# A change to a kernel

A Trainium2 kernel in Tile for eight cores. Each change is traced through the code before it is run; then its result is given, and at the end why.

## The inputs

From the reference program:

~~~python
kernel_name = 'mk_seq_postln_d1_jaxref_r4_82b53e'
~~~

The reference program's inputs, by name, type and shape, before any split over the cores:

~~~text
L0_attn_x: bfloat16 [1, 4096, 256]
L0_attn_Wq: bfloat16 [256, 256]
L0_attn_bq: bfloat16 [256]
L0_attn_Wk: bfloat16 [256, 256]
L0_attn_bk: bfloat16 [256]
L0_attn_Wv: bfloat16 [256, 256]
L0_attn_bv: bfloat16 [256]
L0_attn_Wo: bfloat16 [256, 256]
L0_ffn_w1_w: bfloat16 [1024, 256]
L0_ffn_w1_s: bfloat16 [1024]
L0_ffn_w2_w: bfloat16 [1024, 256]
L0_ffn_w2_s: bfloat16 [1024]
L0_ffn_h1_w: bfloat16 [1024, 1024]
L0_ffn_h1_s: bfloat16 [1024]
L0_ffn_h2_w: bfloat16 [1024, 1024]
L0_ffn_h2_s: bfloat16 [1024]
L0_ffn_w3_w: bfloat16 [256, 1024]
L0_ffn_w3_s: bfloat16 [256]
~~~

## The kernel

This version passes the check below.

~~~python
import numpy as np
import ml_dtypes
import concourse.bass as bass
import concourse.tile as tile
from concourse import mybir
ACT = mybir.ActivationFunctionType
ALU = mybir.AluOpType
BF = mybir.dt.bfloat16
F32 = mybir.dt.float32
S, D, HID = 4096, 256, 1024
GROUPS = [list(range(8))]
EPS = 1e-5
LOG2E = 1.4426950408889634
QSCALE = 128.0 * LOG2E / 16.0
KAPPA = 0.3390
GC = (128.0 * KAPPA) ** 0.5 / 128.0
ND0, ND = 4, 13
YBIAS = 127.0 * 128.0 - 128.0 * KAPPA / 4.0
def input_shard_spec():
    ax = ("core_a", "core_b", "hbm")
    return {
        "L0_attn_Wq": (ax, None),
        "L0_attn_bq": (ax,),
        "L0_attn_Wk": (ax, None),
        "L0_attn_bk": (ax,),
        "L0_attn_Wv": (ax, None),
        "L0_attn_bv": (ax,),
    }
def _consts():
    hd = 16
    exps = -np.arange(0, hd, 2)[: hd // 2].astype(np.float32) / hd
    freqs = (np.float32(10000.0) ** exps).astype(np.float32)
    ang = np.arange(S, dtype=np.float32)[:, None] * freqs[None, :]
    cos, sin = np.cos(ang).T, np.sin(ang).T
    cs = np.zeros((128, S), np.float32)
    for r in range(64):
        i, odd = (r % 16) // 2, r % 2
        cs[r] = cos[i]
        cs[64 + r] = sin[i] if odd else -sin[i]
    selq = np.zeros((128, 128), np.float32)
    selk = np.zeros((128, 2, 32), np.float32)
    comb = np.zeros((128, 2, 17), np.float32)
    for c in range(32):
        for g in range(4):
            selq[c, 32 * g + c] = 1
            selq[64 + c, 32 * g + c] = 1
        h = c // 16
        selk[32 + c, h, c] = 1
        selk[96 + c, h, c] = 1
    for h in range(2):
        for p in range(2):
            for d in range(17):
                comb[32 * (2 * h + p) + d, h, d] = 1
    ident = np.eye(128, dtype=np.float32)
    tab = np.concatenate([selq, selk.reshape(128, 64), comb.reshape(128, 34), ident], axis=1)
    b = ml_dtypes.bfloat16
    return cs.astype(b), tab.astype(b)
def kernel(tc: tile.TileContext, ins: dict, outs: list) -> None:
    nc = tc.nc
    out = outs[0]
    x = ins["L0_attn_x"]
    cs_np, tab_np = _consts()
    cs_d = nc.inline_tensor(cs_np, name="rope_cs")
    tab_d = nc.inline_tensor(tab_np, name="sel_tab")
    pid = nc.sync.partition_id()
    from contextlib import ExitStack
    es = ExitStack()
    cp = es.enter_context(tc.sbuf_pool(name="const", bufs=1))
    wk = es.enter_context(tc.sbuf_pool(name="work", bufs=2))
    pp = es.enter_context(tc.sbuf_pool(name="pp", bufs=6))
    pd_y = es.enter_context(tc.sbuf_pool(name="pd_y", bufs=4))
    pd_t = es.enter_context(tc.sbuf_pool(name="pd_t", bufs=2))
    ps_s = es.enter_context(tc.psum_pool(name="ps_s", bufs=2))
    ps_o = es.enter_context(tc.psum_pool(name="ps_o", bufs=1))
    ps_y = es.enter_context(tc.psum_pool(name="ps_y", bufs=1))
    def sb(shape, dt, name):
        return cp.tile(shape, dt, name=name)
    tab = sb([128, 354], BF, "tab")
    cs = sb([128, S], BF, "cs")
    xT = sb([128, 2, S], BF, "xT")
    wall = sb([128, 256], BF, "wall")
    wv_n = sb([32, 256], BF, "wv_n")
    bqk = sb([128, 1], BF, "bqk")
    bvb = sb([128, 32], BF, "bvb")
    wo_n = sb([128, 2, 256], BF, "wo_n")
    w1T = sb([128, 2, HID], BF, "w1T")
    w2T = sb([128, 2, HID], BF, "w2T")
    h1T = sb([128, 8, HID], BF, "h1T")
    h2T = sb([128, 8, HID], BF, "h2T")
    w3T = sb([128, 8, D], BF, "w3T")
    s_b = sb([128, 4, 8], BF, "s_b")
    s3_b = sb([128, D], BF, "s3_b")
    xown = sb([128, 4, D], BF, "xown")
    nc.scalar.preload_act_table_set("natural_log_exp_and_others")
    xr = x[0, :, :]
    for lo, hi in ((0, 512), (512, 1024), (1024, 2048), (2048, 3072), (3072, 4096)):
        last_x = nc.sync.dma_start_transpose(out=xT[:, :, lo:hi], in_=xr[lo:hi, :])
    wqd, wkd = ins["L0_attn_Wq"], ins["L0_attn_Wk"]
    bqd, bkd = ins["L0_attn_bq"], ins["L0_attn_bk"]
    def col(ap):
        return ap.rearrange("(p o) -> p o", o=1)
    nc.gpsimd.dma_start(out=tab[:], in_=tab_d[:, :])
    nc.scalar.dma_start(out=wall[0:32, :], in_=wqd[:, :])
    nc.scalar.dma_start(out=wall[32:64, :], in_=wkd[:, :])
    for q, wd in ((0, wqd), (1, wkd)):
        for e in range(2):
            (nc.gpsimd, nc.scalar)[q].dma_start(out=wall[64 + 32 * q + e:96 + 32 * q:2, :], in_=wd[1 - e::2, :])
    for c in range(2):
        nc.scalar.dma_start(out=cs[:, c * 512:(c + 1) * 512], in_=cs_d[:, c * 512:(c + 1) * 512])
    nc.gpsimd.dma_start(out=bqk[0:32, :], in_=col(bqd[:]))
    nc.gpsimd.dma_start(out=bqk[32:64, :], in_=col(bkd[:]))
    for q, bd in ((0, bqd), (1, bkd)):
        for e in range(2):
            nc.gpsimd.dma_start(out=bqk[64 + 32 * q + e:96 + 32 * q:2, :], in_=col(bd[1 - e::2]))
    nc.gpsimd.dma_start(out=wv_n[:], in_=ins["L0_attn_Wv"][:, :])
    nc.gpsimd.dma_start(out=bvb[:], in_=ins["L0_attn_bv"][:].rearrange("(o p) -> o p", o=1).to_broadcast([128, 32]))
    for c in range(1, 4):
        nc.scalar.dma_start(out=cs[:, c * 1024:(c + 1) * 1024], in_=cs_d[:, c * 1024:(c + 1) * 1024])
    late = [nc.sync.dma_start(out=xown[:], in_=xr[bass.ds(pid * 512, 512), :].rearrange("(t p) d -> p t d", p=128))]
    late.append(nc.gpsimd.dma_start(out=wo_n[:], in_=ins["L0_attn_Wo"][:, :].rearrange("(t p) i -> p t i", p=128)))
    for i, n in enumerate(["w1_s", "w2_s", "h1_s", "h2_s"]):
        late.append(nc.gpsimd.dma_start(out=s_b[:, i, :], in_=ins["L0_ffn_" + n][:].rearrange("(t p) -> p t", p=128)))
    late.append(nc.gpsimd.dma_start(
        out=s3_b[:], in_=ins["L0_ffn_w3_s"][:].rearrange("(o p) -> o p", o=1).to_broadcast([128, D])))
    for dst, n in ((w1T, "w1"), (w2T, "w2"), (h1T, "h1"), (h2T, "h2"), (w3T, "w3")):
        late.append(nc.sync.dma_start_transpose(out=dst[:], in_=ins[f"L0_ffn_{n}_w"][:, :]))
    for i in late:
        tc.add_manual_dep(i.ins, last_x.ins.name,
                          mybir.DependencyInfo(mybir.DependencyClass.Sync, mybir.DependencyReason.DATA), reason="after x")
    selq = tab[:, 0:128]
    selk = tab[:, 128:192].rearrange("p (h c) -> p h c", h=2)
    comb = tab[:, 192:226]
    ident = tab[:, 226:354]
    lw = sb([128, 2, 128], BF, "lw")
    wvT = sb([128, 2, 32], BF, "wvT")
    pw0 = ps_y.tile([128, 1024], BF, name="pw0", tag="Y")
    for dc in range(2):
        nc.tensor.transpose(pw0[:, dc * 128:(dc + 1) * 128], wall[:, dc * 128:(dc + 1) * 128], ident)
    nc.vector.tensor_copy(lw[:].rearrange("p a b -> p (a b)"), pw0[:, 0:256])
    pw1 = ps_o.tile([128, 1024], BF, name="pw1", tag="O")
    for dc in range(2):
        nc.tensor.transpose(pw1[:, dc * 32:(dc + 1) * 32], wv_n[:, dc * 128:(dc + 1) * 128], ident[0:32, 0:32])
    nc.vector.tensor_copy(wvT[:].rearrange("p a b -> p (a b)"), pw1[:, 0:64])
    bqkf = sb([128, 1], F32, "bqkf")
    nc.vector.tensor_copy(bqkf[:], bqk[:])
    va = sb([128, 32, 2, 32], BF, "va")
    nc.gpsimd.memset(va[:], 0.0)
    nc.gpsimd.memset(va[:, :, :, 16:17], 1.0)
    sf = sb([128, 4, 8], F32, "sf")
    nc.gpsimd.tensor_copy(sf[:], s_b[:])
    epst = sb([128, 1], F32, "epst")
    nc.vector.memset(epst[:], EPS)
    Q = sb([128, 8, 2, 256], BF, "Q")
    KZ = sb([128, 2, 1024], BF, "KZ")
    Qf = Q[:].rearrange("p a b c -> p (a b c)")
    m1s = [sb([128, 512], BF, f"m1_{c}") for c in range(8)]
    def cols(c):
        return slice(c * 512, (c + 1) * 512)
    def qk_proj(c, ps):
        for dc in range(2):
            nc.tensor.matmul(ps, lw[:, dc, :], xT[:, dc, cols(c)], start=dc == 0, stop=dc == 1)
        nc.vector.scalar_tensor_tensor(out=m1s[c][:], in0=ps, scalar=bqkf[:, 0:1], in1=cs[:, cols(c)],
                                       op0=ALU.add, op1=ALU.mult)
    def v_mm(c, ps):
        for j in range(4):
            t = slice(c * 512 + j * 128, c * 512 + (j + 1) * 128)
            for dc in range(2):
                nc.tensor.matmul(ps[:, j * 32:(j + 1) * 32], xT[:, dc, t], wvT[:, dc, :],
                                 start=dc == 0, stop=dc == 1)
    def k_mm(c, ps):
        for j in range(4):
            for h in range(2):
                nc.tensor.matmul(ps[32 * j:32 * j + 32, h * 128:(h + 1) * 128], selk[:, h, :],
                                 m1s[c][:, j * 128:(j + 1) * 128], start=True, stop=True)
    def k_out(c, ps):
        nc.vector.tensor_copy(KZ[:, :, c * 128:(c + 1) * 128], ps.rearrange("p (h k) -> p h k", h=2))
    def v_out(c, ps):
        nc.vector.tensor_tensor(
            out=va[:, 4 * c:4 * c + 4, :, 0:16],
            in0=ps.rearrange("p (j h d) -> p j h d", j=4, h=2),
            in1=bvb[:].rearrange("p (o h d) -> p o h d", o=1, h=2).to_broadcast([128, 4, 2, 16]),
            op=ALU.add)
    def y_tile(name):
        return ps_y.tile([128, 512], F32, name=name, tag="Y")
    woT = sb([128, 2, 256], BF, "woT")
    send = [sb([32, 8, 256], BF, f"send{s}") for s in range(2)]
    attnT = [sb([128, 2, 256], BF, f"attnT{s}") for s in range(2)]
    def tiles(key, nd, lo):
        seq = [(key, i, j, h) for i in range(8)
               for (j, h) in ((0, 0), (1, 1), (2, 0), (3, 1), (1, 0), (0, 1), (3, 0), (2, 1))]
        cand = [u for u in seq if u[1] >= lo]
        dd = [cand[(2 * k + 1) * len(cand) // (2 * nd)] for k in range(nd)]
        return [u for u in seq if u not in dd], dd
    keys = [(s, n) for s in range(2) for n in range(4)]
    a_list, d_list = [], []
    for ci, key in enumerate(keys):
        aa, dd = tiles(key, ND0 if ci == 0 else ND, 5 if ci == 0 else 0)
        a_list += aa
        d_list += dd
    def qk(dst, u):
        (s, n), i, j, h = u
        nc.tensor.matmul(dst, KZ[32 * j:32 * j + 32, h, i * 128:(i + 1) * 128],
                         Q[32 * j:32 * j + 32, 2 * n:2 * n + 2, s, :], start=True, stop=True)
    st = {"ci": 0, "o": None, "cnt": [0, 0], "y": None, "yu": []}
    ready = []
    deferred = []
    jobs = []
    def d_psum(pd, u):
        I16 = mybir.dt.int16
        if st["y"] is None:
            st["y"] = pd_y.tile([128, 2, 512], I16, name="yt")
            st["yu"] = []
        b = len(st["yu"])
        nc.vector.tensor_scalar(out=st["y"][:, b, :], in0=pd[:], scalar1=YBIAS, scalar2=0.0,
                                op0=ALU.add, op1=ALU.max)
        st["yu"].append(u)
        if b == 1:
            d_close()
    def d_close():
        I16 = mybir.dt.int16
        us = st["yu"]
        w = len(us)
        yt = st["y"][:, 0:w, :]
        st["y"] = None
        ht = pd_t.tile([128, 2, 512], I16, name="ht")[:, 0:w, :]
        gt = pd_t.tile([128, 2, 512], BF, name="gt")[:, 0:w, :]
        zt = pd_t.tile([128, 2, 512], BF, name="zt")[:, 0:w, :]
        pt = pd_y.tile([128, 2, 512], I16, name="ptd")
        def first(r):
            nc.vector.tensor_scalar(out=ht, in0=yt, scalar1=127, scalar2=None, op0=ALU.bitwise_and)
            nc.vector.tensor_scalar(out=gt, in0=ht, scalar1=-64.0, scalar2=GC, op0=ALU.add, op1=ALU.mult)
        def second(r):
            nc.vector.tensor_tensor(out=zt, in0=gt, in1=gt, op=ALU.mult)
            nc.vector.tensor_tensor(out=pt[:, 0:w, :], in0=yt, in1=zt, op=ALU.add)
            for b, u in enumerate(us):
                ready.append((r + 2, u, pt[:, b, :].bitcast(BF)))
        deferred.extend([first, second])
    def finish_job(key, osb):
        s, n = key
        pc = y_tile("pc")
        for q in range(4):
            nc.tensor.matmul(pc[:, q * 34:(q + 1) * 34], osb[:, q * 128:(q + 1) * 128], comb, start=True, stop=True)
        pcv = pc[:, 0:136].rearrange("p (q h e) -> p q h e", q=4, h=2)
        rc = wk.tile([128, 4, 2, 1], F32, name="rc")
        nc.vector.reciprocal(rc[:], pcv[:, :, :, 16:17])
        at = wk.tile([128, 4, 2, 16], BF, name="at")
        nc.vector.tensor_tensor(out=at[:], in0=pcv[:, :, :, 0:16], in1=rc[:].to_broadcast([128, 4, 2, 16]), op=ALU.mult)
        yield
        ptr = ps_y.tile([128, 512], BF, name="ptr", tag="Y")
        for q in range(4):
            nc.tensor.transpose(ptr[0:32, q * 128:(q + 1) * 128], at[:, q, :, :].rearrange("p h d -> p (h d)"), ident)
        nc.vector.tensor_copy(send[s][:, 2 * n:2 * n + 2, :].rearrange("p a f -> p (a f)"), ptr[0:32, :])
        if n == 3:
            exchange(s)
        yield
    def kv_job(c):
        ps = y_tile("pqk")
        qk_proj(c, ps[:])
        yield
        ps = y_tile("pkv")
        k_mm(c, ps[:, 0:256])
        k_out(c, ps[:, 0:256])
        v_mm(c, ps[:, 256:384])
        v_out(c, ps[:, 256:384])
        yield
    def q_job(c):
        ps = y_tile("pq")
        nc.tensor.matmul(ps[:], selq, m1s[c][:], start=True, stop=True)
        nc.vector.tensor_scalar(out=Qf[:, cols(c)], in0=ps[:], scalar1=QSCALE, scalar2=None, op0=ALU.mult)
        yield
    def wo_job():
        wo_p = sb([128, 2, 2, 128], BF, "wo_p")
        for ot in range(2):
            for h in range(2):
                nc.gpsimd.tensor_copy(wo_p[:, ot, h, :].rearrange("p (r d) -> p r d", r=8),
                                      wo_n[:, ot, :].rearrange("p (r h d) -> p h r d", r=8, h=2)[:, h, :, :])
        yield
        pw = ps_y.tile([128, 1024], BF, name="pw", tag="Y")
        for h in range(2):
            for ot in range(2):
                nc.tensor.transpose(pw[:, h * 256 + ot * 128:h * 256 + ot * 128 + 128], wo_p[:, ot, h, :], ident)
        nc.vector.tensor_copy(woT[:].rearrange("p h o -> p (h o)"), pw[:, 0:512])
        yield
    def attn_out_job(s):
        rr, mvs, rss = [], [], []
        for t in range(2):
            pa = y_tile("pa")
            for h in range(2):
                nc.tensor.matmul(pa[:, 0:256], attnT[s][:, h, t * 128:(t + 1) * 128], woT[:, h, :],
                                 start=h == 0, stop=h == 1)
            r = wk.tile([128, 256], F32, name=f"ra{t}")
            nc.vector.tensor_tensor(out=r[:], in0=pa[:, 0:256], in1=xown[:, 2 * s + t, :], op=ALU.add)
            stt = wk.tile([128, 6], F32, name="st")
            nc.vector.bn_stats(stt[:], r[:])
            mv = wk.tile([128, 2], F32, name=f"mv{t}")
            nc.vector.bn_aggr(mv[:], stt[:])
            rr.append(r)
            mvs.append(mv)
            yield
        for t in range(2):
            rs = wk.tile([128, 2], F32, name=f"rs{t}")
            nc.scalar.activation(rs[:, 0:1], mvs[t][:, 1:2], ACT.Ln, bias=epst[:, 0:1])
            nc.scalar.activation(rs[:, 1:2], rs[:, 0:1], ACT.Exp, scale=-0.5)
            rss.append(rs)
        yield
        for t in range(2):
            for dst in (x1b, x1):
                nc.vector.tensor_scalar(out=dst[:, 2 * s + t, :], in0=rr[t][:], scalar1=mvs[t][:, 0:1],
                                        scalar2=rss[t][:, 1:2], op0=ALU.subtract, op1=ALU.mult)
        yield
        px = ps_y.tile([128, 2, 512], BF, name="px", tag="Y")
        for dc in range(2):
            for t in range(2):
                nc.tensor.transpose(px[:, dc, t * 128:(t + 1) * 128], x1b[:, 2 * s + t, dc * 128:(dc + 1) * 128], ident)
        nc.vector.tensor_copy(x1T[:, :, s * 256:(s + 1) * 256], px[:, :, 0:256])
        yield
    x1 = sb([128, 4, 256], F32, "x1")
    x1b = sb([128, 4, 256], BF, "x1b")
    x1T = sb([128, 2, 512], BF, "x1T")
    def exchange(s):
        with tc.collective(replica_groups=GROUPS, shared_outs=[attnT[s][:]], sems=2) as cc:
            tot = []
            for h in range(2):
                inc = cc.remote_dma_broadcast_einops(
                    attnT[s][:, h, :], send[s][16 * h:16 * h + 16, :, :].rearrange("p a f -> p (a f)"),
                    remote_sem=cc.sems[h], rearrange="R p (S f) -> S (R p) f")
                tot.append(inc)
            for h in range(2):
                cc.wait_inc(cc.sems[h], tot[h], acquire=[attnT[s][:, h, :]])
    def layernorm(r, x1f, x1b):
        st = wk.tile([128, 6], F32, name="st")
        nc.vector.bn_stats(st[:], r)
        mv = wk.tile([128, 2], F32, name="mv")
        nc.vector.bn_aggr(mv[:], st[:])
        rs = wk.tile([128, 2], F32, name="rs")
        nc.scalar.activation(rs[:, 0:1], mv[:, 1:2], ACT.Ln, bias=epst[:, 0:1])
        nc.scalar.activation(rs[:, 1:2], rs[:, 0:1], ACT.Exp, scale=-0.5)
        if x1f is not None:
            nc.vector.tensor_scalar(out=x1f, in0=r, scalar1=mv[:, 0:1], scalar2=rs[:, 1:2],
                                    op0=ALU.subtract, op1=ALU.mult)
        nc.vector.tensor_scalar(out=x1b, in0=r, scalar1=mv[:, 0:1], scalar2=rs[:, 1:2],
                                op0=ALU.subtract, op1=ALU.mult)
    x1 = sb([128, 4, 256], F32, "x1")
    x1b = sb([128, 4, 256], BF, "x1b")
    x1T = sb([128, 2, 512], BF, "x1T")
    def ffn():
        xTf = xT[:].rearrange("p a b -> p (a b)")
        hA = xTf[:, 0:4096].rearrange("p (o n) -> p o n", o=8)
        hBs = [xTf[:, 4096:8192].rearrange("p (o n) -> p o n", o=8), cs[:].rearrange("p (o n) -> p o n", o=8)]
        for ot in range(8):
            os_ = slice(ot * 128, (ot + 1) * 128)
            pa = ps_s.tile([128, 3, 512], F32, name="pst", tag="S")
            for g, w in enumerate((w1T, w2T)):
                for dc in range(2):
                    nc.tensor.matmul(pa[:, g, :], w[:, dc, os_], x1T[:, dc, :], start=dc == 0, stop=dc == 1)
            sl = wk.tile([128, 512], BF, name="sl")
            nc.scalar.activation(sl[:], pa[:, 0, :], ACT.Silu, scale=sf[:, 0, ot:ot + 1])
            nc.vector.scalar_tensor_tensor(out=hA[:, ot, :], in0=pa[:, 1, :], scalar=sf[:, 1, ot:ot + 1], in1=sl[:],
                                           op0=ALU.mult, op1=ALU.mult)
        cur = hA
        for li, w in enumerate((h1T, h2T)):
            nxt = hBs[li]
            for ot in range(8):
                if ot % 3 == 0:
                    pa = ps_s.tile([128, 3, 512], F32, name="pst", tag="S")
                for f in range(8):
                    nc.tensor.matmul(pa[:, ot % 3, :], w[:, f, ot * 128:(ot + 1) * 128], cur[:, f, :],
                                     start=f == 0, stop=f == 7)
                nc.scalar.activation(nxt[:, ot, :], pa[:, ot % 3, :], ACT.Gelu, scale=sf[:, 2 + li, ot:ot + 1])
            cur = nxt
        ov = out[0, :, :].rearrange("(r t p) d -> p r t d", r=8, t=4)
        for s in range(2):
            yo = wk.tile([128, 2, 256], BF, name="yo")
            for t in range(2):
                pa = ps_y.tile([128, 512], F32, name="py", tag="Y")
                tt = 2 * s + t
                for f in range(8):
                    nc.tensor.matmul(pa[:, 0:256], cur[:, f, tt * 128:(tt + 1) * 128], w3T[:, f, :],
                                     start=f == 0, stop=f == 7)
                r = wk.tile([128, 256], F32, name="r")
                nc.vector.tensor_tensor(out=r[:], in0=pa[:, 0:256], in1=s3_b[:], op=ALU.mult)
                nc.vector.tensor_tensor(out=r[:], in0=r[:], in1=x1[:, tt, :], op=ALU.add)
                layernorm(r[:], None, yo[:, t, :])
            every = wk.tile([128, 8, 2, 256], BF, name="every")
            with tc.collective(replica_groups=GROUPS, shared_outs=[every[:]], sems=1) as cc:
                inc = cc.remote_dma_broadcast_einops(every[:].rearrange("p r t d -> p r (t d)"),
                                                     yo[:].rearrange("p t d -> p (t d)"),
                                                     remote_sem=cc.sems[0], repeat="R p f -> S p R f")
                cc.wait_inc(cc.sems[0], inc, acquire=[every[:]])
            for t in range(2):
                nc.sync.dma_start(out=ov[:, :, 2 * s + t, :], in_=every[:, :, t, :])
    def pick(lst, used, ok):
        for k, u in enumerate(lst[:12]):
            if u[2] not in used and ok(u):
                return lst.pop(k)
        return lst.pop(0)
    def av_batch(r):
        if st["ci"] >= 8:
            return
        key = keys[st["ci"]]
        mine = [it for it in ready if it[0] <= r and it[1][0] == key]
        quads = 2 if len(mine) > 6 else 1
        if st["o"] is None and mine:
            st["o"] = ps_o.tile([128, 512], F32, name="po", tag="O")
            st["cnt"] = [0, 0]
        for _ in range(quads):
            got = [0, 0]
            for it in list(mine):
                h = it[1][3]
                if got[h] >= 2:
                    continue
                got[h] += 1
                mine.remove(it)
                ready.remove(it)
                _, (_, i, j, _), p = it
                k = st["cnt"][h]
                cg = 2 * h + k % 2
                nc.tensor.matmul(st["o"][32 * cg:32 * cg + 32, :], va[:, 4 * i + j, h, :], p,
                                 start=k < 2, stop=k >= 30, skip_group_check=True)
                st["cnt"][h] += 1
        if st["cnt"] == [32, 32]:
            osb = wk.tile([128, 512], BF, name="osb")
            nc.vector.tensor_copy(osb[:], st["o"][:])
            jobs.insert(0, finish_job(key, osb))
            st["o"] = None
            st["cnt"] = [0, 0]
            st["ci"] += 1
    def step_job():
        while jobs:
            try:
                next(jobs[0])
                return True
            except StopIteration:
                jobs.pop(0)
        return False
    with tc.manual_schedule(engines={mybir.EngineType.PE, mybir.EngineType.Activation, mybir.EngineType.DVE}):
        for c in range(2):
            pst = ps_s.tile([128, 3, 512], F32, name="pst", tag="S")
            qk_proj(c, pst[:, 0, :])
            pv = (y_tile("pv") if c == 0 else ps_o.tile([128, 512], F32, name="pv1", tag="O"))
            v_mm(c, pv[:, 0:128])
            nc.tensor.matmul(pst[:, 1, :], selq, m1s[c][:], start=True, stop=True)
            k_mm(c, pst[:, 2, 0:256])
            nc.scalar.mul(Qf[:, cols(c)], pst[:, 1, :], QSCALE)
            k_out(c, pst[:, 2, 0:256])
            v_out(c, pv[:, 0:128])
        for c in range(2, 8):
            jobs.append(kv_job(c))
        for c in range(2, 8):
            jobs.append(q_job(c))
        jobs.append(wo_job())
        r = 0
        out0_at = None
        while st["ci"] < 8 or jobs:
            if out0_at is not None and r >= out0_at:
                jobs.append(attn_out_job(0))
                out0_at = None
            A = []
            if a_list:
                pst = ps_s.tile([128, 3, 512], F32, name="pst", tag="S")
                for b in range(min(3, len(a_list))):
                    A.append(pick(a_list, [u[2] for u in A], lambda u: True))
                    qk(pst[:, b, :], A[b])
            did = step_job()
            lead = (keys.index(d_list[0][0]) - (keys.index(a_list[0][0]) if a_list else 8)) if d_list else 9
            if not did and d_list and lead <= 1 and r >= 12:
                u = pick(d_list, [v[2] for v in A], lambda v: v[0] == d_list[0][0])
                pd = y_tile("pd")
                qk(pd[:], u)
                d_psum(pd, u)
                if not d_list and st["y"] is not None:
                    d_close()
            if A:
                pt = pp.tile([128, 3, 512], BF, name="pt", tag="P")
                na = len(A)
                nc.scalar.activation(pt[:, 0:na, :], pst[:, 0:na, :], ACT.Exp, scale=1.0 / (128.0 * LOG2E))
                for b, u in enumerate(A):
                    ready.append((r + 2, u, pt[:, b, :]))
            ci0 = st["ci"]
            av_batch(r)
            if ci0 == 3 and st["ci"] == 4:
                out0_at = r + 14
            if deferred:
                deferred.pop(0)(r)
            r += 1
            assert r < 400
        for _ in attn_out_job(1):
            pass
    ffn()
    es.close()
~~~

## The check

Each version is built for the chip and then run in the instruction-level simulator with its race detector on. The run must end, and the outputs must be finite and agree with the reference within bounds. A version can fail by a data race, a semaphore race, a deadlock, NaN or inf, wrong values, a read of memory that it has not written, or a refusal by the build. The simulator fills memory that was never written with NaN and refuses most reads of bytes that still belong to an earlier tile. Tile gives a tile its slot at its first write; tiles of one tag take their slots in the order in which the code first writes them, while other ready work may be reordered; a deadlock over slots is found when the kernel is built.

## Change 1, to the kernel above

~~~diff
--- before.py
+++ after.py
@@ -15,6 +15,7 @@
 KAPPA = 0.3390
 GC = (128.0 * KAPPA) ** 0.5 / 128.0
 ND0, ND = 4, 13
+RT = 1331
 YBIAS = 127.0 * 128.0 - 128.0 * KAPPA / 4.0
 def input_shard_spec():
     ax = ("core_a", "core_b", "hbm")
@@ -201,7 +202,7 @@
         (s, n), i, j, h = u
         nc.tensor.matmul(dst, KZ[32 * j:32 * j + 32, h, i * 128:(i + 1) * 128],
                          Q[32 * j:32 * j + 32, 2 * n:2 * n + 2, s, :], start=True, stop=True)
-    st = {"ci": 0, "o": None, "cnt": [0, 0], "y": None, "yu": []}
+    st = {"t": 0, "last": None, "ci": 0, "o": None, "cnt": [0, 0], "y": None, "yu": []}
     ready = []
     deferred = []
     jobs = []
@@ -226,15 +227,36 @@
         gt = pd_t.tile([128, 2, 512], BF, name="gt")[:, 0:w, :]
         zt = pd_t.tile([128, 2, 512], BF, name="zt")[:, 0:w, :]
         pt = pd_y.tile([128, 2, 512], I16, name="ptd")
-        def first(r):
+        def op_h(r):
             nc.vector.tensor_scalar(out=ht, in0=yt, scalar1=127, scalar2=None, op0=ALU.bitwise_and)
+        def op_g(r):
             nc.vector.tensor_scalar(out=gt, in0=ht, scalar1=-64.0, scalar2=GC, op0=ALU.add, op1=ALU.mult)
-        def second(r):
+        def op_z(r):
             nc.vector.tensor_tensor(out=zt, in0=gt, in1=gt, op=ALU.mult)
+        def op_p(r):
             nc.vector.tensor_tensor(out=pt[:, 0:w, :], in0=yt, in1=zt, op=ALU.add)
             for b, u in enumerate(us):
                 ready.append((r + 2, u, pt[:, b, :].bitcast(BF)))
-        deferred.extend([first, second])
+        deferred.append([(op_h, 335), (op_g, 335), (op_z, 602), (op_p, 602)])
+    def dve(cost, start):
+        st["t"] = max(st["t"], start) + cost
+        st["last"] = None
+    def run_deferred(r, limit):
+        while deferred:
+            for avoid in (True, False):
+                c = [ch for ch in deferred
+                     if not (avoid and ch is st["last"]) and st["t"] + ch[0][1] + (0 if avoid else 125) <= limit]
+                if c:
+                    break
+            if not c:
+                return
+            ch = c[0]
+            op, cost = ch.pop(0)
+            st["t"] += cost + (125 if ch is st["last"] else 0)
+            op(r)
+            st["last"] = ch
+            if not ch:
+                deferred.remove(ch)
     def finish_job(key, osb):
         s, n = key
         pc = y_tile("pc")
@@ -340,9 +362,6 @@
                                     op0=ALU.subtract, op1=ALU.mult)
         nc.vector.tensor_scalar(out=x1b, in0=r, scalar1=mv[:, 0:1], scalar2=rs[:, 1:2],
                                 op0=ALU.subtract, op1=ALU.mult)
-    x1 = sb([128, 4, 256], F32, "x1")
-    x1b = sb([128, 4, 256], BF, "x1b")
-    x1T = sb([128, 2, 512], BF, "x1T")
     def ffn():
         xTf = xT[:].rearrange("p a b -> p (a b)")
         hA = xTf[:, 0:4096].rearrange("p (o n) -> p o n", o=8)
@@ -421,6 +440,7 @@
         if st["cnt"] == [32, 32]:
             osb = wk.tile([128, 512], BF, name="osb")
             nc.vector.tensor_copy(osb[:], st["o"][:])
+            dve(598, r * RT + 1180)
             jobs.insert(0, finish_job(key, osb))
             st["o"] = None
             st["cnt"] = [0, 0]
@@ -461,13 +481,17 @@
                 for b in range(min(3, len(a_list))):
                     A.append(pick(a_list, [u[2] for u in A], lambda u: True))
                     qk(pst[:, b, :], A[b])
+            st["t"] = max(st["t"], r * RT)
             did = step_job()
+            if did:
+                dve(650, r * RT + 900)
             lead = (keys.index(d_list[0][0]) - (keys.index(a_list[0][0]) if a_list else 8)) if d_list else 9
-            if not did and d_list and lead <= 1 and r >= 12:
+            if not did and d_list and lead <= 1 and r >= 10 and st["t"] <= r * RT + 750:
                 u = pick(d_list, [v[2] for v in A], lambda v: v[0] == d_list[0][0])
                 pd = y_tile("pd")
                 qk(pd[:], u)
                 d_psum(pd, u)
+                dve(598, r * RT + 640)
                 if not d_list and st["y"] is not None:
                     d_close()
             if A:
@@ -480,8 +504,7 @@
             av_batch(r)
             if ci0 == 3 and st["ci"] == 4:
                 out0_at = r + 14
-            if deferred:
-                deferred.pop(0)(r)
+            run_deferred(r, (r + 1) * RT + 700)
             r += 1
             assert r < 400
         for _ in attn_out_job(1):
~~~

### Trace

1. Hunks in order.
 - `RT = 1331` is a Python number.
 - `st` gains `t` and `last`, Python state only.
 - `d_close` splits `first`/`second` into four closures on the same tiles (`ht`, `gt`, `zt`, bufs 2; `yt`, `ptd`, bufs 4) and appends one chain of (op, cost) pairs.
 - `dve` and `run_deferred` are new and decide where those ops fall in the DVE order.
 - The second `x1`, `x1b`, `x1T` allocations go.
 - `av_batch` charges 598 after the `osb` copy.
 - The main loop charges 650 for a job and 598 for a D unit, and changes the D gate to `r >= 10 and st["t"] <= r * RT + 750`.
 - `deferred.pop(0)(r)` becomes `run_deferred(r, (r + 1) * RT + 700)`.

2. Removed tiles: is any `x1` name left without a writer? The earlier `x1 = sb([128, 4, 256], F32, "x1")` block after `attn_out_job` remains. `attn_out_job` writes it and `ffn` reads it through the same closure names, so one tile each serves both. Nothing is lost here.

3. Operands: each split op keeps its former operands, dtypes and engine. `op_p` still appends to `ready` only after it emits the `pt` write, so no AV matmul is emitted ahead of its producer. Within one chain, h, g, z, p are popped in order. Values are not affected by the split; what moves is the emission round.

4. First trips: when do D units start? `jobs` holds six `kv_job` (2 yields), six `q_job` (1) and `wo_job` (2): 12 + 6 + 2 = 20 steps. So `did` is true for r = 0..19, and `r >= 10` has no effect there. Key 0 has 60 A units, three per round, so A of key 0 is taken exactly in r = 0..19. From r = 20 the A units belong to key 1, and the four D units of key 0 are issued at r = 20..23.

5. Budget in a D round, relative to r*RT. `dve(598, r * RT + 640)` gives t = 640 + 598 = 1238 when t came in at or below 640. The limit is 1331 + 700 = 2031, leaving 793. That holds one 602 op (1840), or two 335 ops of different chains (1908). Two 335 ops of one chain cost 335 + 335 + 125 = 795, ending at 2033 > 2031, so they do not fit. The carry into the next round is at most 2031 - 1331 = 700, so the gate at 750 never stops a D unit after an ordinary D round.

6. By hand from r = 20:
 - r20: t enters at 1550 - 1331 = 219; D, `yt1` half full.
 - r21: D, C1 closes; C1h (1573).
 - r22: D; C1g (1573); C1z would cost 727 more and does not fit.
 - r23: D, C2 closes (second half of key 0's D units); C1z (1840).
 - r24: D; C1p (1840), ready at 26.
 - r25: D, C3 closes; C2h, C3h.
 - r26: D; C2g, C3g.
 - r27: D, C4 closes; C2z.
 - r28: D; C2p, `ready.append((r + 2, ...))` gives 30.

 Key 0 therefore cannot reach `st["cnt"] == [32, 32]` before r = 30. Before the change the same pair ran `first` at r23 and `second` at r24, ready at 26.

7. What depends on that round? `av_batch` takes only `it[1][0] == key` for `keys[st["ci"]]`. With `ci` still 0, no key 1 probability tile is read by the PE until r = 31, as `ci` increments at the end of r = 30. Key 1 A tiles start at r = 20: `pt = pp.tile(..., tag="P")` with `pp` bufs=6. The tiles of r20..r25 fill the six slots, since the last of key 0 is from r19 and the r20 tile has no AV before r31. The `Exp` of r26 writes the seventh, so it needs the AV reads of the r20 tile, emitted at r31.

8. Does the PE reach r31? `pst` is tag "S" with `ps_s` bufs=2. The r28 `pst` takes the slot of r26, which is released only after the `Exp` of r26 has read it. So: r28's `qk` waits for r26's `Exp`; that `Exp` waits for the r31 AV matmuls; and these stand after r28's `qk` on the PE. `manual_schedule` names PE, Activation and DVE, so the emitted order appears to be held on all three. That is a closed cycle. Under the old rounds, key 0 ended at r26 and key 1's AV began at r27; r27's `qk` needed only r25's `Exp`, so the chain just closed in time.

9. Could the hand counts be off by a round or two? The cycle exists if key 1's AV begins at r28 or later; it begins at r31, three rounds to spare. C2p cannot come earlier: r23 and r24 are each filled by one 602 op, and C2 then needs h, g, z, p in four separate rounds, because a 335 op of the same chain does not fit twice in one D round.

10. Remaining place, `yt` slots (bufs 4). A chain costs 335*2 + 602*2 = 1874, while two D rounds offer 1586, so backlog grows. Continuing:
 - r30: the `osb` charge gives 1836, no op.
 - r31, r32: job rounds at 1550 allow only C4h and C4g.
 - r33: C3p. r34: C4z. r35: C4p.
 - r36: C5h, C6h. r37: C5g, C6g, with `yt5`..`yt8` all live.
 - r38: D opens `yt9`, which needs `yt5` freed by C5p, emitted later on the same DVE order.

 This is a second cycle of the same kind, later in the program.

11. `ht`/`gt`/`zt` (bufs 2): up to r28 the third tile of each tag comes after the first one's last reader (C3h after C1g, C3g after C1z). No earlier fault is seen there.

12. Weighing: there are no value, race or legality faults in the ops themselves. The regrouped DVE work finishes key 0 four rounds later, and the "P" and "S" slots form a wait cycle at r26/r28/r31, certain under the manual order and expected to surface while slots are assigned at build. The `yt` cycle would follow. The forecast is a deadlock.

Verdict before the run: it deadlocks (chance of passing: 4 in 100).

### Result

The version deadlocked.

~~~text
concourse.bass_interp.DeadlockException: Deadlock detected!
Tile pt_694 (needed by I-695, InstActivation from kernel.py::500) is waiting for a slot of tag 'P' of pool 'pp' (bufs=6); all of that tag's slots are held by pt_613, pt_629, pt_643, pt_657, pt_668, pt_682.
Tile pst_714 (needed by I-715, InstMatmult from kernel.py::203) is waiting for a slot of tag 'S' of pool 'ps_s' (bufs=2); all of that tag's slots are held by pst_686, pst_700.
If the tiles on a line above must be live at the same time, raise bufs= for their tag or give some of them another tag.
Core 0, ins I-712, InstActivation from kernel.py::500 deadlocked waiting for instruction I-695, InstActivation from kernel.py::500 to start in instruction I-712
Core 0, ins I-716, InstMatmult from kernel.py::203 deadlocked waiting for instruction I-715, InstMatmult from kernel.py::203 to start in instruction I-716
Core 0, ins I-717, InstMatmult from kernel.py::203 deadlocked waiting for instruction I-715, InstMatmult from kernel.py::203 to start in instruction I-717
Core 0, ins I-721, InstTensorScalarPtr from kernel.py::215 deadlocked waiting for instruction I-719, InstMatmult from kernel.py::203 to complete in instruction I-721
Core 0, ins I-723, InstActivation from kernel.py::500 deadlocked waiting for instruction I-715, InstMatmult from kernel.py::203 to complete in instruction I-723
Core 0, ins I-723, InstActivation from kernel.py::500 deadlocked waiting for instruction I-717, InstMatmult from kernel.py::203 to complete in instruction I-723
Core 0, ins I-723, InstActivation from kernel.py::500 deadlocked waiting for instruction I-712, InstActivation from /opt
~~~

## Why change 1 failed

Another version passed the same check. Against the failing version (the hunks that bear on the fault; 3 others are left out):

~~~diff
--- before.py
+++ after.py
@@ -14,7 +14,8 @@
 QSCALE = 128.0 * LOG2E / 16.0
 KAPPA = 0.3390
 GC = (128.0 * KAPPA) ** 0.5 / 128.0
-ND0, ND = 4, 13
+DBG = 1
+LEAD = 15
 RT = 1331
 YBIAS = 127.0 * 128.0 - 128.0 * KAPPA / 4.0
 def input_shard_spec():
@@ -68,7 +69,8 @@
     es = ExitStack()
     cp = es.enter_context(tc.sbuf_pool(name="const", bufs=1))
     wk = es.enter_context(tc.sbuf_pool(name="work", bufs=2))
-    pp = es.enter_context(tc.sbuf_pool(name="pp", bufs=6))
+    pp = es.enter_context(tc.sbuf_pool(name="pp", bufs=8))
+    pd_p = es.enter_context(tc.sbuf_pool(name="pd_p", bufs=8))
     pd_y = es.enter_context(tc.sbuf_pool(name="pd_y", bufs=4))
     pd_t = es.enter_context(tc.sbuf_pool(name="pd_t", bufs=2))
     ps_s = es.enter_context(tc.psum_pool(name="ps_s", bufs=2))
@@ -186,25 +188,20 @@
     woT = sb([128, 2, 256], BF, "woT")
     send = [sb([32, 8, 256], BF, f"send{s}") for s in range(2)]
     attnT = [sb([128, 2, 256], BF, f"attnT{s}") for s in range(2)]
-    def tiles(key, nd, lo):
-        seq = [(key, i, j, h) for i in range(8)
-               for (j, h) in ((0, 0), (1, 1), (2, 0), (3, 1), (1, 0), (0, 1), (3, 0), (2, 1))]
-        cand = [u for u in seq if u[1] >= lo]
-        dd = [cand[(2 * k + 1) * len(cand) // (2 * nd)] for k in range(nd)]
-        return [u for u in seq if u not in dd], dd
     keys = [(s, n) for s in range(2) for n in range(4)]
-    a_list, d_list = [], []
-    for ci, key in enumerate(keys):
-        aa, dd = tiles(key, ND0 if ci == 0 else ND, 5 if ci == 0 else 0)
-        a_list += aa
-        d_list += dd
+    todo = [(key, i, j, h) for key in keys for i in range(8)
+            for (j, h) in ((0, 0), (1, 1), (2, 0), (3, 1), (1, 0), (0, 1), (3, 0), (2, 1))]
     def qk(dst, u):
         (s, n), i, j, h = u
         nc.tensor.matmul(dst, KZ[32 * j:32 * j + 32, h, i * 128:(i + 1) * 128],
                          Q[32 * j:32 * j + 32, 2 * n:2 * n + 2, s, :], start=True, stop=True)
-    st = {"t": 0, "last": None, "ci": 0, "o": None, "cnt": [0, 0], "y": None, "yu": []}
+    d_set = set()
+    st = {"t": 0, "dn": 0, "last": None, "ci": 0, "o": None, "cnt": [0, 0], "y": None, "yu": []}
     ready = []
     deferred = []
+    q_done = {0, 1}
+    kv_done = {0, 1}
+    slow = []
     jobs = []
     def d_psum(pd, u):
         I16 = mybir.dt.int16
@@ -226,7 +223,7 @@
         ht = pd_t.tile([128, 2, 512], I16, name="ht")[:, 0:w, :]
         gt = pd_t.tile([128, 2, 512], BF, name="gt")[:, 0:w, :]
         zt = pd_t.tile([128, 2, 512], BF, name="zt")[:, 0:w, :]
-        pt = pd_y.tile([128, 2, 512], I16, name="ptd")
+        pt = pd_p.tile([128, 2, 512], I16, name="ptd")
         def op_h(r):
             nc.vector.tensor_scalar(out=ht, in0=yt, scalar1=127, scalar2=None, op0=ALU.bitwise_and)
         def op_g(r):
@@ -408,11 +407,15 @@
                 cc.wait_inc(cc.sems[0], inc, acquire=[every[:]])
             for t in range(2):
                 nc.sync.dma_start(out=ov[:, :, 2 * s + t, :], in_=every[:, :, t, :])
-    def pick(lst, used, ok):
-        for k, u in enumerate(lst[:12]):
-            if u[2] not in used and ok(u):
-                return lst.pop(k)
-        return lst.pop(0)
+    def have(u):
+        (_, n), i, _, _ = u
+        return i in kv_done and 2 * n in q_done and 2 * n + 1 in q_done
+    def pick(lo, used):
+        c = [u for u in todo[lo:lo + 10] if have(u)]
+        u = next((u for u in c if u[2] not in used), c[0] if c else None)
+        if u is not None:
+            todo.remove(u)
+        return u
     def av_batch(r):
         if st["ci"] >= 8:
             return
@@ -429,6 +432,7 @@
                 if got[h] >= 2:
                     continue
                 got[h] += 1
+                st["dn"] -= it[1] in d_set
                 mine.remove(it)
                 ready.remove(it)
                 _, (_, i, j, _), p = it
@@ -467,33 +472,37 @@
         for c in range(2, 8):
             jobs.append(kv_job(c))
         for c in range(2, 8):
-            jobs.append(q_job(c))
-        jobs.append(wo_job())
+            slow.append(q_job(c))
+        slow.append(wo_job())
         r = 0
         out0_at = None
-        while st["ci"] < 8 or jobs:
+        while st["ci"] < 8 or jobs or slow:
             if out0_at is not None and r >= out0_at:
-                jobs.append(attn_out_job(0))
+                slow.append(attn_out_job(0))
                 out0_at = None
             A = []
-            if a_list:
+            if todo:
                 pst = ps_s.tile([128, 3, 512], F32, name="pst", tag="S")
-                for b in range(min(3, len(a_list))):
-                    A.append(pick(a_list, [u[2] for u in A], lambda u: True))
+                for b in range(min(3, len(todo))):
+                    A.append(pick(0, [u[2] for u in A]))
                     qk(pst[:, b, :], A[b])
             st["t"] = max(st["t"], r * RT)
-            did = step_job()
+            did = step_job(r)
             if did:
                 dve(650, r * RT + 900)
-            lead = (keys.index(d_list[0][0]) - (keys.index(a_list[0][0]) if a_list else 8)) if d_list else 9
-            if not did and d_list and lead <= 1 and r >= 10 and st["t"] <= r * RT + 750:
-                u = pick(d_list, [v[2] for v in A], lambda v: v[0] == d_list[0][0])
+            free = (st["y"] is not None or len(deferred) <= 1) and st["dn"] <= 12
+            u = None
+            if not did and free and st["t"] <= r * RT + 750:
+                u = pick(LEAD, [v[2] for v in A])
+            if u is not None:
                 pd = y_tile("pd")
                 qk(pd[:], u)
                 d_psum(pd, u)
+                st["dn"] += 1
+                d_set.add(u)
                 dve(598, r * RT + 640)
-                if not d_list and st["y"] is not None:
-                    d_close()
+            if len(todo) <= LEAD and st["y"] is not None:
+                d_close()
             if A:
                 pt = pp.tile([128, 3, 512], BF, name="pt", tag="P")
                 na = len(A)
~~~

The wait is over "P" slots in `pp` (bufs=6).

`run_deferred` meters out the polynomial chains. A D round leaves 2031 - 1238 = 793. That fits one 602 op, or two 335 ops of different chains, but not two of one chain (795). Key 0's second pair closes at r23, yet its `op_p` comes at r28, so `ready` gives 30. Before the change it gave 26.

`av_batch` takes only `it[1][0] == key`, so key 1's tiles, made from r20, are not read before r31. Tiles r20 to r25 fill six slots. By this count pt_694 is the r26 tile, pst_686 and pst_700 those of r26 and r27, and pst_714 that of r28; numbering the tiles and instructions of r26 and r27 on from pst_686 gives I-695, pst_700, I-712 and pst_714, as in the message. The r28 `qk` waits for the r26 `Exp`, which waits for AV matmuls later on PE. The message shows the slots held and the next tiles waiting; the order on PE comes from `manual_schedule`, which names that engine. The old rounds were protected because key 1's AV came at r27, before the r28 `qk`.

The repair drops the separate `d_list`. It picks D units by `pick(LEAD, ...)`, ahead of A, and gates them by `free`, with `bufs=8`. This cures the cause. Eight slots alone would still close the cycle (r28 `Exp`, r30 `qk`, r31 AV; not run).

On a chip. The build stops while the instructions are being ordered, so no program exists and nothing reaches a chip.

The trace in hindsight. The forecast was right, by the true cause. Steps 6 to 8 decided it: C2p at r28, key 0 complete at r30, key 1's AV at r31, against the r26 `Exp` and r28 `qk`. The message shows the same shape: six "P" holders, the next `Exp` blocked, and, two rounds on, a `qk` blocked behind two "S" holders.

Recounted: 60 A units in r0 to r19, 2033 against 2031, 1840, 1908, 1836 and 1874 all hold.

Step 8 guessed that the order is held on three engines ("appears to be held"); the message's lines for Activation (I-712 behind I-695) and for PE (I-716 behind I-715) fit this but do not prove it, since the first two instructions write tiles of one tag and the other two write one tile, and the message has no such line for DVE. Step 10's `yt9` cycle at r38 follows from the code but was not run. The passing version opens a pair only with `len(deferred) <= 1`, so lacks it.

To carry over. When a change delays the producers of a group's last tiles while the consumer drains groups in order, count the rounds until the next group is first read, and compare them with the slots its tiles fill and with the double-buffered PSUM tag ahead of those reads on the same engine.
